# A change to a kernel

A Trainium2 kernel in raw Bass. Each change is traced through the code before it is run; then its result is given, and at the end why.

## The kernel

This version passes the check below. Parts that the changes do not touch are left out, as marked.

~~~python
from contextlib import ExitStack
import numpy as np
import concourse.bass as bass
from concourse import mybir
ALU = mybir.AluOpType
ACT = mybir.ActivationFunctionType
AXX = mybir.AxisListType.X
F32 = mybir.dt.float32
F32R = mybir.dt.float32r
I32 = mybir.dt.int32
U32 = mybir.dt.uint32
P = 128
IMAGES, TOKENS_IMG = 4, 256
T = IMAGES * TOKENS_IMG
NT = T // P
C = 192
CH = 96
NCH = C // CH
GROUP = C // 32
HEADS, D = 12, 16
HG = 32
HPC = P // HG
HC = HEADS // HPC
QKC = 2 * HC
HALF = T // 2
TOPK = 2
# ... lines 27 to 30 left out
EMPTY_ROW = 8192
C_IDENT = 0
C_GAVG = C_IDENT + P
C_TRI = C_GAVG + CH
C_IOTA = C_TRI + P
C_MASK = C_IOTA + P
C_TOK1 = C_MASK + TOKENS_IMG
C_BLK = C_TOK1 + TOPK * NT
C_SUBT = C_BLK + NB1 + 1
C_SUM = C_SUBT + NT * E1
C_LOW = C_SUM + HPC
C_ALL = C_LOW + 1
def constants():
# ... lines 44 to 55 left out
    c[:E1, C_SUBT:C_SUBT + NT * E1] = np.tile(e[:, None] < e[None, :], (1, NT))
# ... lines 57 to 61 left out
        self.l, self.E, self.NB, self.I, self.IC, self.hid = n, experts, blocks, inner, inner // P, hid
# ... lines 63 to 96 left out
        self.sum_ready = sem(f"L{n}_sum_ready")
def build(nc, d, out):
    with ExitStack() as ctx:
        def sb(name, shape, dt=F32):
            return ctx.enter_context(nc.sbuf_tensor(name, shape, dt))
        def sem(name):
            return ctx.enter_context(nc.semaphore(name))
        bank = ctx.enter_context(nc.psum_tensor("bank", [P, 8, 512], F32))
        xn_rows = [nc.dram_tensor(f"xn_rows{l}", [T, C], F32).ap() for l in range(2)]
        y_rows = [nc.dram_tensor(f"y_rows{l}", [TOPK * T, C], F32).ap() for l in range(2)]
        def by_tile(ap):
            return ap.rearrange("(j p) c -> p j c", p=P)
# ... lines 109 to 117 left out
        minus_low = const[:, C_LOW:C_LOW + 1]
        ones = sb("ones", [P, P])
        with nc.sbuf_tensor("w_first", [P, E1 * NCH * 2 * I1], F32) as w_first:
            pass
        wg_up = w_first[0:CH, :].rearrange("p (e k g i) -> p e k g i", e=E1, k=NCH, g=2)
# ... lines 123 to 150 left out
        q_parts = sb("q_parts", [P, HC, T], F32R)
        k_high = sb("k_high", [P, HC, T], F32R)
        k_low = sb("k_low", [P, HC, T], F32R)
# ... lines 154 to 157 left out
        def w_parts(k, c, m):
            o = NCH * QKC * P + k * C if c is None else (k * QKC + c) * P
            return w_high[:, o:o + m], w_low[:, o:o + m]
        w_second = sb("w_second", [P, E1 * (I1 // P) * C])
        fc2 = w_second[:, 0:E0 * (I0 // P) * C]
        per_expert = NCH * 2 * I1
        EARLY = a // per_expert
        MIDDLE = (a + 3 * HC * T) // per_expert
        fc2_b = w_second[:, E0 * (I0 // P) * C:(E0 * (I0 // P) + E0) * C]
        w2_b = w_second[:, (E0 * (I0 // P) + E0) * C:(E0 * (I0 // P) + E0 + 1) * C]
        with nc.sbuf_tensor("scratch", [P, 4096], F32) as scratch:
            pass
        with nc.sbuf_tensor("xn_high", [P, NCH, T], F32R) as xn_high:
            with nc.sbuf_tensor("xn_low", [P, NCH, T], F32R) as xn_low:
# ... lines 172 to 175 left out
        TABLES = TOPK * NT * (P + 2 * (NB1 + 1))
        sb("behind_tables", [P, 4096 - TABLES])
        def scratch_at(o, *dims):
            n = int(np.prod(dims))
            ap = scratch[:, o:o + n]
            return ap.rearrange("p (a b) -> p a b", a=dims[0]) if len(dims) == 2 else ap.rearrange(
                "p (a b c) -> p a b c", a=dims[0], b=dims[1])
# ... lines 183 to 211 left out
        SCAN_PAD = NT // 2
        scan = sb("scan", [P, 3, SCAN_PAD + NT, E1])
        before = sb("before", [P, NT + 1, E1])
# ... lines 215 to 236 left out
        def y_back_at(ap, tiles):
            return ap.rearrange("p (k j c) -> p k j c", k=TOPK, j=tiles)
        y_back = [[y_back_at(w_first[:, o:o + TOPK * NT // 2 * C], NT // 2)
                   for o in (E0 * NCH * I0, E0 * NCH * I0 + NCH * 2 * I0 + (I0 // P) * (C + T))],
                  [y_back_at(w_first[:, o:o + TOPK * NT // 4 * C], NT // 4)
                   for o in range(0, TOPK * NT * C, TOPK * NT // 4 * C)]]
        diag_w = scratch_at(0, TOPK * NT, P)
        neg_max = sb("neg_max", [P, 4, 4])
        exp_sum = sb("exp_sum", [P, 4, 4])
        exp_inv = sb("exp_inv", [P, 2, 4])
        o_inv = sb("o_inv", [P, 2, HPC])
        o_inv_wide = act_h[:, 0:2 * P].rearrange("p (a g d) -> p a g d", a=2, g=HPC)
        q_high = [act_h, hid_t]
        e1 = [scratch_at(1024 * i, 4, TOKENS_IMG) for i in range(3)]
        p2_t = [scratch_at(3072, 4, TOKENS_IMG),
                xn_t_room[:, 0, :].rearrange("p (a b) -> p a b", a=4),
                g_room[:].rearrange("p a (b c) -> p (a b) c", b=2)]
        s_const, s_gate0, s_sh0, s_fc1, s_fc2 = (sem(n) for n in (
            "const_loaded", "gate0_loaded", "shared0_loaded", "fc1_loaded", "fc2_loaded"))
        s_attw, s_gate1, s_sh1, s_w1a, s_w1b = (sem(n) for n in (
            "out_w_loaded", "gate1_loaded", "shared1_loaded", "gate_up_loaded", "down_loaded"))
        s_x = [sem(f"x_loaded_chunk{k}") for k in range(NCH)]
        s_qkvw, w_high_ready, w_low_ready, xn_low_ready = (
            sem("qkv_w_loaded"), sem("qkv_w_high_ready"), sem("qkv_w_low_ready"), sem("xn_low_ready"))
        s_w13, s_tables = sem("w13_loaded"), sem("tables_loaded")
        filled = sem("fills_done")
# ... lines 263 to 268 left out
        tp_ps = sem("norm_transposed_in_psum")
        tp_out = sem("norm_transposes_copied")
        xn_stored = sem("xn_rows_stored")
        xn_tok_ready = sem("xn_tok_ready")
        layers = []
        for l, (E, NB, I) in enumerate(((E0, NB0, I0), (E1, NB1, I1))):
            layers.append(Layer(l, E, NB, I, (hid0, hid1)[l], sem))
        L0, L1 = layers
        qk_ps, v_ps, v_out = sem("qk_in_psum"), sem("v_in_psum"), sem("v_copied")
        high_ready, parts_ready = sem("qk_high_part_ready"), sem("qk_parts_ready")
        sc_ps, nmax_ready, e1_ready, att_ready = (
            sem("scores_in_psum"), sem("neg_max_ready"), sem("exp_ready"), sem("att_ready"))
        att_t_ps, p2_ready, av_ps = sem("att_t_in_psum"), sem("p2_ready"), sem("av_in_psum")
        o_raw_ready, sums_ps, inv_ready, wide_ready, spread_ps = (
            sem("o_raw_ready"), sem("sums_in_psum"), sem("inverse_sums_ready"), sem("inverse_sums_repeated"),
            sem("inverse_sums_in_psum"))
        o_ready, proj_ps, x_new = sem("o_ready"), sem("proj_in_psum"), sem("x_updated")
        out_done = sem("out_stored")
        def chained(eng, s):
            n = [0]
            def step(ins):
                n[0] += 1
                ins.then_inc(s, 1)
            def join():
                eng.wait_ge(s, n[0])
            def go(ins):
                step(ins)
                join()
            return step, join, go
        N_HEADS = IMAGES * HEADS
        N_PAIRS = N_HEADS // 2
        N_CHUNKS = N_HEADS // HPC
        PAIRS_CHUNK = HPC // 2
        VALUES, SUMS, SPREAD, PROJECT = 1, 2, 3, 4
        def chunk_at(p, lag):
            c = (p - lag + 1) // PAIRS_CHUNK - 1
            return None if (p - lag + 1) % PAIRS_CHUNK or c < 0 or c >= N_CHUNKS else c
        def image_at(p):
            c = chunk_at(p, PROJECT)
            return c // HC if c is not None and c % HC == HC - 1 else None
        STEPS = range(N_PAIRS + PROJECT)
        SUMS_AT = TOKENS_IMG
        PASSES = ((0, 0), (1, 0), (0, 1))
        plan = {
            0: (["logits", (0, 0), (0, 1), "rows", (1, 0), "count", (1, 1), "rank", (2, 0), "expert", (2, 1), (3, 0),
                 (3, 1), "slots", (4, 0), (4, 1), (5, 0), (5, 1), (6, 0), (6, 1), "first rows", (7, 0), (7, 1)],
                ["top2", 0, "pads", 1, "ended", "expert", "blocks", "places", 2, "slots", 3, "weights", 4, "diag0", 5,
                 "diag1", 6, 7]),
            1: ([(2, 0), "count", (2, 1), "rank", (3, 0), "expert", (3, 1), (4, 0), (4, 1), (5, 0), "slots",
                 (5, 1), "out0", "out1", "out2", "first rows"],
                [0, "top2", 1, "pads", 2, "ended", "expert", "blocks", "places", 3, "slots", 4, 5, "weights"]),
        }
        SUM_BANKS = ((0, 3, 4, 5, 6, 7, 3, 4), (2, 3, 4, 0, 5, 6, 7, 1))
        def sum_at(L, j):
            return bank[:, SUM_BANKS[L.l][j], 0:C]
        SECOND_HALF = 3
        def bc(ap, axis, shape):
            return ap.unsqueeze(axis).to_broadcast(shape)
        block = ctx.enter_context(nc.Block())
        def bring_back(eng, L, k):
            for i in range(2):
                eng.wait_ge(L.scattered[i], 16 * ((L.NB + 1 - i) // 2))
            parts = len(y_back[L.l])
            for q in range(parts):
                eng.dma_start(y_back[L.l][q][:, k], by_tile(y_rows[L.l])
                              [:, k * NT + q * NT // parts:k * NT + (q + 1) * NT // parts]).then_inc(L.y_in[q], 16)
        @block.sync
        def _(sp):
# ... lines 337 to 349 left out
            sp.dma_start(fc2_b, d["fc2_b"]).then_inc(s_fc2b, 16)
            sp.wait_ge(tp_out, NT // 2)
            sp.dma_start(by_tile(xn_rows[0]), xn_tok[:]).then_inc(xn_stored, 16)
            sp.dma_start(wqkv[:, 0:NCH * QKC * P], d["wqk"].rearrange("p k c m -> p (k c m)")).then_inc(s_qkvw, 16)
            sp.dma_start(wqkv[:, NCH * QKC * P:], d["wv"].rearrange("p k c -> p (k c)")).then_inc(s_qkvw, 16)
            sp.dma_start(gate_w[1][0:CH], d["gate1"]).then_inc(s_gate1, 16)
            sp.dma_start(gate_w[1][CH:CH + 1, 1, :], d["bias1"]).then_inc(s_gate1, 16)
            sp.dma_start(sh1[:], d["sh1"]).then_inc(s_sh1, 16)
            sp.dma_start(sh1d[:], d["sh1d"]).then_inc(s_sh1, 16)
            bring_back(sp, L0, 0)
            for s in L0.y_in[0:2]:
                sp.wait_ge(s, 16 * TOPK)
            sp.dma_start(wo, d["wo"]).then_inc(s_attw, 16)
            for e in range(EARLY):
                sp.dma_start(wg_up[:, e], d["gate_up"][:, e]).then_inc(s_w1a, 16)
            sp.wait_ge(x_biased, 1)
            sp.dma_start(w_second[:], d["down"]).then_inc(s_w1b, 16)
            sp.wait_ge(sc_ps, N_PAIRS)
            for e in range(EARLY, MIDDLE):
                sp.dma_start(wg_up[:, e], d["gate_up"][:, e]).then_inc(s_w1a, 16)
            sp.wait_ge(xn_tok_ready, 2 * NT)
            sp.dma_start(by_tile(xn_rows[1]), xn_tok[:]).then_inc(xn_stored, 16)
            for e in range(MIDDLE, E1):
                sp.dma_start(wg_up[:, e], d["gate_up"][:, e]).then_inc(s_w1a, 16)
            bring_back(sp, L1, 0)
            for q in range(4):
                t = slice(q * NT // 4, (q + 1) * NT // 4)
                sp.wait_ge(L1.sum_ready, (q + 1) * NT // 4)
                sp.dma_start(by_tile(out)[:, t], x_tok[:, t]).then_inc(out_done, 16)
            sp.wait_ge(out_done, 16 * 4)
        def pool_blocks(pool, L):
            pool.wait_ge(L.slots_ready, 1)
            pool.wait_ge(xn_stored, 16 * (L.l + 1))
            def gather(b):
                pool.indirect_dma_start(
                    rows[b % 2][:], None, xn_rows[L.l],
                    bass.IndirectOffsetOnAxis(slot_tok[:, b:b + 1].bitcast(U32), 0),
                    bounds_check=T - 1, oob_is_err=False).then_inc(L.rows_in[b % 2], 16)
            def scatter(b):
                pool.wait_ge(L.y_ready, b + 1)
                pool.indirect_dma_start(
                    y_rows[L.l], bass.IndirectOffsetOnAxis(slot_row[:, b:b + 1].bitcast(U32), 0), y[b % 2][:], None,
                    bounds_check=TOPK * T - 1, oob_is_err=False).then_inc(L.scattered[b % 2], 16)
            AHEAD = 4
# ... lines 394 to 403 left out
        def _(pool):
# ... lines 405 to 412 left out
            pool.wait_ge(x_tok_in, 32)
            nc.gpsimd.tensor_tensor(x_tok[:], x_tok[:], bc(w2_b, 1, [P, NT, C]), ALU.add).then_inc(x_biased, 1)
            pool_blocks(pool, L0)
            for c in range(N_CHUNKS):
# ... lines 417 to 423 left out
        def tp_bank(which, n):
            return 6 + n % 2 if which == 0 else (1, 2, 6, 7)[n] if which == 1 else (1, 2, 0, 7)[n]
        def act_norm_transposes(act, which, pairs):
            for n in pairs:
                act.wait_ge(tp_ps, which * (NT // 2) + n + 1)
                src = bank[:, tp_bank(which, n), :]
                if which == 0:
                    ins = nc.scalar.copy(xn_tok[:, 2 * n:2 * n + 2, :],
                                         src[:, 0:2 * C].rearrange("p (j c) -> p j c", c=C))
                else:
                    ins = nc.scalar.copy((xn_high if which == 1 else xn_t)[0:CH, :, 2 * n * P:(2 * n + 2) * P],
                                         src[0:CH].rearrange("p (k t) -> p k t", k=NCH))
                ins.then_inc(tp_out, 1)
        def act_std(act, which, half):
            act.wait_ge(var_ready, 2 * which + half)
            tiles = tok_rstd[:, half * NT // 2:(half + 1) * NT // 2]
            nc.scalar.sqrt(tiles, tiles).then_inc(std_ready, 1)
        def act_shared(act, L, s):
            ic = s % L.IC
            act.wait_ge(L.sh_a_ps, s + 1)
            if s >= 2:
                act.wait_ge(L.sh_h_ready, s - 1)
            if L.l == 0:
                ins = nc.scalar.activation(g_sh[s % 2][:], bank[:, 4 + s % 2, :], ACT.Gelu,
                                           bias=b13[:, 0, ic:ic + 1])
            else:
                ins = nc.scalar.activation(g_sh[s % 2][:], bank[:, 4 + s % 2, :], ACT.Silu)
            ins.then_inc(L.sh_g_ready, 1)
        def act_rows(act, L, b):
            act.wait_ge(L.rows_t_ps, b + 1)
            nc.scalar.copy(rows_t[0:CH], bank[0:CH, 0, 0:NCH * P].rearrange("p (k t) -> p k t", k=NCH)
                           ).then_inc(L.rows_t_ready, 1)
        def act_block(act, L, b):
            act.wait_ge(L.first_ps, b + 1)
            if L.l == 0:
                nc.scalar.activation(act_h[:], bank[:, 5, :], ACT.Gelu).then_inc(L.hid_ready, 1)
            else:
                if not isinstance(b, int) or b > 0:
                    act.wait_ge(L.hid_ready, b)
                nc.scalar.activation(act_g[:], bank[:, 5, 0:I1], ACT.Silu).then_inc(L.gate_act, 1)
        def act_blocks(act, L):
# ... lines 465 to 468 left out
            if L.l == 0:
                act.wait_ge(s_qkvw, 32)
                nc.scalar.copy(w_high, wqkv).then_inc(w_high_ready, 1)
            with act.Fori(0, (L.NB - 1) // 2) as i:
                for u in range(2):
# ... lines 474 to 477 left out
        def _(act):
            act.wait_ge(var_ready, 1)
            nc.scalar.sqrt(grp_rstd[:], grp_rstd[:]).then_inc(std_ready, 1)
            for s in range(2 * L0.IC):
                act_shared(act, L0, s)
                if s == 0:
                    act_norm_transposes(act, 0, range(NT // 2))
                if s == 3:
                    act.wait_ge(L0.gap_ready, 1)
                    nc.scalar.activation(gap_e[:], gap[:], ACT.Exp).then_inc(L0.gap_exp, 1)
                if s == 6:
                    act_rows(act, L0, 0)
            act_blocks(act, L0)
            bring_back(act, L0, 1)
            act_std(act, 1, 0)
            act_norm_transposes(act, 1, (0, 1))
            act_std(act, 1, 1)
            for n in range(2 * QKC):
                c, half = n % QKC, n // QKC
                if n == SECOND_HALF:
                    act_norm_transposes(act, 1, (2, 3))
                act.wait_ge(qk_ps, n + 1)
                if c < HC:
                    if n >= 2:
                        act.wait_ge(parts_ready, n - 1)
                    ins = nc.scalar.copy(q_high[n % 2][:].bitcast(F32R), bank[:, n % 6, :])
                else:
                    ins = nc.scalar.mul(k_high[:, c - HC, half * HALF:(half + 1) * HALF], bank[:, n % 6, :],
                                        D ** -0.5)
                ins.then_inc(high_ready, 1)
            def exp_scores(p):
                act.wait_ge(nmax_ready, p + 1)
                if p >= 3:
                    act.wait_ge(att_t_ps, p - 2)
                for q in range(4):
                    ins = nc.scalar.activation(e1[p % 3][:, q, :], bank[:, 2 * (p % 2) + q // 2, (q % 2) * 256:(q % 2 + 1) * 256],
                                               ACT.Exp, bias=neg_max[:, p % 4, q:q + 1],
                                               accum_out=exp_sum[:, p % 4, q:q + 1])
                ins.then_inc(e1_ready, 1)
            def exp_att(p):
                act.wait_ge(att_t_ps, p + 1)
                if p >= 3:
                    act.wait_ge(av_ps, (p - 3) // PAIRS_CHUNK + 1)
                nc.scalar.activation(p2_t[p % 3].rearrange("p a b -> p (a b)"),
                                     bank[:, 4:6, :].rearrange("p a b -> p (a b)"), ACT.Exp).then_inc(p2_ready, 1)
            def out_copy(c):
                act.wait_ge(av_ps, c + 1)
                if c >= 2:
                    act.wait_ge(o_ready, c - 1)
                nc.scalar.copy(o_raw[:, c % 2, :], bank[:, 6, 0:TOKENS_IMG]).then_inc(o_raw_ready, 1)
            act.wait_ge(v_ps, NT // 2)
            exp_scores(0)
            exp_scores(1)
            for p in STEPS:
                if p + 2 < N_PAIRS:
                    exp_scores(p + 2)
                if chunk_at(p, VALUES) is not None:
                    out_copy(chunk_at(p, VALUES))
                if p < N_PAIRS:
                    exp_att(p)
            act_std(act, 2, 0)
            act_norm_transposes(act, 2, (0, 1))
            act_std(act, 2, 1)
            act_shared(act, L1, 0)
            act_norm_transposes(act, 2, (2, 3))
            for s in range(1, 2 * L1.IC):
                act_shared(act, L1, s)
            act.wait_ge(L1.gap_ready, 1)
# ... lines 546 to 549 left out
        def _(dve):
            v = nc.vector
            step, join, go = chained(dve, dve_c)
            for k in range(NCH):
                dve.wait_ge(s_x[k], 16)
                for img in range(IMAGES):
                    step(v.bn_stats(chan_stats[:, k * IMAGES + img, :],
                                    x_t[:, k, img * TOKENS_IMG:(img + 1) * TOKENS_IMG]))
            join()
            for n in range(NCH * IMAGES):
                v.bn_aggr(chan_mv[:, n, :], chan_stats[:, n, :]).then_inc(chan_ready, 1)
            dve.wait_ge(gmean_ps, 1)
            go(v.tensor_copy(grp_mean[:], bank[0:CH, 0, 0:NCH * IMAGES]))
            go(v.tensor_tensor(chan_dev[:], chan_mv[:, :, 0], grp_mean[:], ALU.subtract))
            go(v.tensor_tensor(chan_dev[:], chan_dev[:], chan_dev[:], ALU.mult))
            v.tensor_tensor(chan_dev[:], chan_dev[:], chan_mv[:, :, 1], ALU.add).then_inc(dev_ready, 1)
            dve.wait_ge(gvar_ps, 1)
            v.tensor_scalar(grp_rstd[:], bank[0:CH, 0, 64:64 + NCH * IMAGES], 1e-5, None, ALU.add
# ... lines 568 to 570 left out
            for img in range(IMAGES):
                for k in range(NCH):
                    n = k * IMAGES + img
                    span = slice(img * TOKENS_IMG, (img + 1) * TOKENS_IMG)
                    v.tensor_scalar(xn_t[0:CH, k, span], x_t[:, k, span], grp_mean[:, n:n + 1],
                                    grp_rstd[:, n:n + 1], ALU.subtract, ALU.mult).then_inc(xn_t_ready, 1)
            def route(L, stage):
                E, NBP = L.E, L.NB + 1
# ... lines 579 to 638 left out
                elif stage == "expert":
                    dve.wait_ge(L.expert_ps, 1)
                    for g, size in enumerate(L.sizes):
                        v.tensor_scalar(blk_weights[:, g, 0:NBP], bank[0:1, 3, 264:264 + NBP], float(E - 1),
                                        float(size), ALU.min, ALU.mult).then_inc(L.expert_ready, 1)
                elif stage == "blocks":
                    n = TOPK * NT
# ... lines 646 to 674 left out
            def add_tile(L, j):
                dve.wait_ge(L.sum_ps, j + 1)
                if L.l == 0 and j == 0:
                    dve.wait_ge(x_biased, 1)
                v.tensor_tensor(x_tok[:, j, :], x_tok[:, j, :], sum_at(L, j), ALU.add).then_inc(L.sum_ready, 1)
            def w_low_parts():
                dve.wait_ge(w_high_ready, 1)
                for q in range(4):
                    q = slice(q * qkv_size // 4, (q + 1) * qkv_size // 4)
                    v.tensor_tensor(w_low[:, q], wqkv[:, q], w_high[:, q].bitcast(F32), ALU.subtract
                                    ).then_inc(w_low_ready, 1)
            def hid_copy(L, b):
                dve.wait_ge(L.hid_t_ps, b + 1)
                v.tensor_copy(hid_t[:, 0:L.I], bank[:, 7, 0:L.I]).then_inc(L.hid_t_ready, 1)
            def product(L, b):
                dve.wait_ge(L.up_ps, b + 1)
                dve.wait_ge(L.gate_act, b + 1)
                v.tensor_tensor(act_h[:, 0:I1], bank[:, 6, 0:I1], act_g[:], ALU.mult).then_inc(L.hid_ready, 1)
            def result(L, b, u, turn):
                if L.l == 0:
                    at = dve.value_load(blk_weights[0:1, 2, bass.ds(b, 1)], min_val=0, max_val=(E0 - 1) * C)
                dve.wait_ge(L.y_ps, b + 1)
                if not isinstance(turn, int) or turn > 0:
                    dve.wait_ge(L.scattered[u], turn * 16)
                if L.l:
                    ins = v.tensor_copy(y[u][:], bank[:, 1, 0:C])
                else:
                    ins = v.tensor_tensor(y[u][:], bank[:, 1, 0:C], fc2_b[:, bass.ds(at, C)], ALU.add)
                ins.then_inc(L.y_ready, 1)
            def blocks(L):
# ... lines 705 to 731 left out
                result(L, L.NB - 1, (L.NB - 1) % 2, (L.NB - 1) // 2)
            def ln_stats(half):
                tiles = range(half * NT // 2, (half + 1) * NT // 2)
                for j in tiles:
                    step(v.bn_stats(tok_stats[:, j, :], x_tok[:, j, :]))
                join()
                for j in tiles:
                    step(v.bn_aggr(tok_mv[:, j, :], tok_stats[:, j, :]))
                join()
                t = slice(tiles[0], tiles[-1] + 1)
                v.tensor_scalar(tok_rstd[:, t], tok_mv[:, t, 1], 1e-5, None, ALU.add).then_inc(var_ready, 1)
            def ln_rows(which, half):
                tiles = range(half * NT // 2, (half + 1) * NT // 2)
                t = slice(tiles[0], tiles[-1] + 1)
                dve.wait_ge(std_ready, 2 * which + half)
                go(v.reciprocal(tok_rstd[:, t], tok_rstd[:, t]))
                for j in tiles:
                    v.tensor_scalar(xn_tok[:, j, :], x_tok[:, j, :], tok_mv[:, j, 0:1], tok_rstd[:, j:j + 1],
                                    ALU.subtract, ALU.mult).then_inc(xn_tok_ready, 1)
            def stage(L, s):
                if isinstance(s, int):
                    shared(L, s)
                else:
                    route(L, s)
            for s in plan[0][1]:
                stage(L0, s)
            blocks(L0)
            for j in range(NT // 2):
                add_tile(L0, j)
            dve.wait_ge(L0.sum_ready, NT // 2)
            ln_stats(0)
            ln_rows(1, 0)
            def xn_low_parts(pairs):
                for n in pairs:
                    dve.wait_ge(tp_out, NT // 2 + n + 1)
                    t = slice(2 * n * P, (2 * n + 2) * P)
                    v.tensor_tensor(xn_low[0:CH, :, t], bank[0:CH, tp_bank(1, n), :].rearrange("p (k t) -> p k t", k=NCH),
                                    xn_high[0:CH, :, t].bitcast(F32), ALU.subtract).then_inc(xn_low_ready, 1)
            for j in range(NT // 2, NT):
                add_tile(L0, j)
                if j == NT - 2:
                    xn_low_parts((0, 1))
            dve.wait_ge(L0.sum_ready, NT)
            ln_stats(1)
            ln_rows(1, 1)
            for n in range(2 * QKC):
                c, half = n % QKC, n // QKC
                if n == SECOND_HALF:
                    xn_low_parts((2, 3))
                span = slice(half * HALF, (half + 1) * HALF)
                dve.wait_ge(high_ready, n + 1)
                if c < HC:
                    ins = v.scalar_tensor_tensor(q_parts[:, c, span], q_high[n % 2][:], minus_low,
                                                 bank[:, n % 6, :], ALU.mult, ALU.add)
                else:
                    ins = v.scalar_tensor_tensor(k_low[:, c - HC, span], bank[:, n % 6, :], D ** -0.5,
                                                 k_high[:, c - HC, span].bitcast(F32), ALU.mult, ALU.subtract)
                ins.then_inc(parts_ready, 1)
            def neg_maximum(p):
                dve.wait_ge(sc_ps, p + 1)
                b = 2 * (p % 2)
                v.tensor_reduce(neg_max[:, p % 4, :], bank[:, b:b + 2, :].rearrange("p b (a k) -> p (b a) k", a=2),
                                AXX, ALU.max, negate=True).then_inc(nmax_ready, 1)
            dve.wait_ge(filled, 1)
            for n in range(NT // 2):
                dve.wait_ge(v_ps, n + 1)
                v.tensor_copy(v_tok[:, 2 * n:2 * n + 2, :, 0:D].rearrange("p j h d -> p (j h) d"),
                              bank[:, 6 + n % 2, 0:2 * C].rearrange("p (m d) -> p m d", d=D)
# ... lines 800 to 802 left out
            def attention(p):
                dve.wait_ge(e1_ready, p + 1)
                go(v.reciprocal(exp_inv[:, p % 2, :], exp_sum[:, p % 4, :]))
                for q in range(4):
                    ins = v.scalar_tensor_tensor(e1[p % 3][:, q, :], e1[p % 3][:, q, :], exp_inv[:, p % 2, q:q + 1],
                                                 mask, ALU.mult, ALU.mult)
                    if q < 3:
                        step(ins)
                ins.then_inc(att_ready, 1)
            def invert_sums(c):
                dve.wait_ge(sums_ps, c + 1)
                if c:
                    dve.wait_ge(wide_ready, c)
                v.reciprocal(o_inv[:].rearrange("p a h -> p (a h)"),
                             bank[:, 6, SUMS_AT:SUMS_AT + 2 * HPC]).then_inc(inv_ready, 1)
            def out_norm(c):
                dve.wait_ge(spread_ps, c + 1)
                if c >= HC:
                    dve.wait_ge(proj_ps, c // HC)
                v.tensor_tensor(o_t[:, c % HC, :], o_raw[:, c % 2, :], bank[:, 7, 0:TOKENS_IMG], ALU.mult
                                ).then_inc(o_ready, 1)
            def residual(img):
                dve.wait_ge(proj_ps, img + 1)
                go(v.tensor_tensor(x_tok[:, 2 * img:2 * img + 2, :], x_tok[:, 2 * img:2 * img + 2, :],
                                   bank[:, 7, 0:2 * C].rearrange("p (j c) -> p j c", c=C), ALU.add))
                dve.sem_inc(x_new, 1)
            neg_maximum(2)
            for p in STEPS:
                if p < N_PAIRS:
                    attention(p)
                if p == N_PAIRS:
                    ln_stats(0)
                if p == N_PAIRS + 2:
                    ln_rows(2, 0)
                if chunk_at(p, SUMS) is not None:
                    invert_sums(chunk_at(p, SUMS))
                if chunk_at(p, SPREAD) is not None:
                    out_norm(chunk_at(p, SPREAD))
                if p + 3 < N_PAIRS:
                    neg_maximum(p + 3)
                if image_at(p) is not None:
                    residual(image_at(p))
            ln_stats(1)
            ln_rows(2, 1)
# ... lines 847 to 852 left out
        def _(pe):
            def tile(j):
                return slice(j * P, (j + 1) * P)
            def route(L, stage):
                E, NBP = L.E, L.NB + 1
# ... lines 858 to 861 left out
                elif stage == "rank":
                    pe.wait_ge(L.pads_ready, 1)
                    pe.wait_ge(s_tables, 16)
                    pe.wait_ge(tp_out, NT // 2)
                    dst = bank[:, 7, 0:NT * E].rearrange("p (j e) -> p j e", e=E)
                    subt = const[0:E, C_SUBT:C_SUBT + NT * E1].rearrange("p (j e) -> p j e", e=E1)[:, :, 0:E]
# ... lines 868 to 886 left out
            def logits(L, j):
                rows_k = CH + 1 if L.l else CH
                for k in range(NCH):
                    kr = rows_k if k == 1 else CH
                    ins = pe.matmul(bank[:, 3, j * L.E:(j + 1) * L.E], xn_t[0:kr, k, tile(j)],
                                    gate_w[L.l][0:kr, k, :], start=(k == 0), stop=(k == NCH - 1))
                if j % (NT // 2) == NT // 2 - 1:
                    ins.then_inc(L.logits_ps, 1)
            def shared(L, s, g):
                half, ic = s // L.IC, s % L.IC
                w = w13 if L.l == 0 else sh1
                bk, done = ((4, L.sh_a_ps), (1, L.sh_c_ps))[g]
                if s >= 2:
                    pe.wait_ge(L.sh_g_ready if g == 0 else L.sh_h_ready, s - 1)
                for k in range(NCH):
                    ins = pe.matmul(bank[:, bk + s % 2, :], w[:, k, g, ic * P:(ic + 1) * P],
                                    xn_t[0:CH, k, half * HALF:(half + 1) * HALF],
                                    start=(k == 0), stop=(k == NCH - 1))
                ins.then_inc(done, 1)
            def out_tile(L, j):
                w = w2 if L.l == 0 else sh1d[:]
                half = j // (NT // 2)
                pe.wait_ge(L.sh_h_ready, (half + 1) * L.IC)
                if j == 0:
                    pe.wait_ge(L.sh_g_ready, 2 * L.IC)
# ... lines 912 to 922 left out
            def add_experts(L, j):
                pe.wait_ge(L.diag_ready, TOPK * NT)
                tiles = NT // len(y_back[L.l])
                pe.wait_ge(L.y_in[j // tiles], 16 * TOPK)
                for k in range(TOPK):
                    ins = pe.matmul(sum_at(L, j), diag_w[:, k * NT + j, :], y_back[L.l][j // tiles][:, k, j % tiles, :],
                                    start=False, stop=(k == TOPK - 1))
                ins.then_inc(L.sum_ps, 1)
            def rows_transpose(L, b, u, n):
                pe.wait_ge(L.rows_in[u], (n + 1) * 16)
                for k in range(NCH):
                    ins = pe.transpose(bank[0:CH, 0, tile(k)], rows[u][:, k * CH:(k + 1) * CH], ident)
                ins.then_inc(L.rows_t_ps, 1)
            def weights(L, b, g):
                tensor, size = (w_first, w_second)[g], L.sizes[g]
                start = pe.value_load(blk_weights[0:1, g, bass.ds(b, 1)], min_val=0, max_val=(L.E - 1) * size)
                def part(rows, o, n):
                    return tensor[0:rows, o:o + (L.E - 1) * size + n][:, bass.ds(start, n)]
                return part
            def first(L, b, w):
# ... lines 943 to 949 left out
                else:
                    for g, done in enumerate((L.first_ps, L.up_ps)):
                        for k in range(NCH):
                            ins = pe.matmul(bank[:, 5 + g, 0:I1], rows_t[0:CH, k, :], w(CH, (k * 2 + g) * I1, I1),
                                            start=(k == 0), stop=(k == NCH - 1))
                        ins.then_inc(done, 1)
            def hid_transpose(L, b):
                pe.wait_ge(L.hid_ready, b + 1)
                for ic in range(L.IC):
                    ins = pe.transpose(bank[:, 7, tile(ic)], act_h[:, tile(ic)], ident)
                ins.then_inc(L.hid_t_ps, 1)
            def second(L, b, w, first_block=False):
                pe.wait_ge(L.hid_t_ready, b + 1)
                if not first_block:
                    pe.wait_ge(L.y_ready, b)
                for ic in range(L.IC):
                    ins = pe.matmul(bank[:, 1, 0:C], hid_t[:, tile(ic)],
                                    w(P, ic * C, C),
                                    start=(ic == 0), stop=(ic == L.IC - 1))
                ins.then_inc(L.y_ps, 1)
            def blocks(L):
# ... lines 971 to 977 left out
                else:
                    pe.wait_ge(s_w1a, 16 * E1)
                    pe.wait_ge(s_w1b, 16)
                first(L, 0, w0)
# ... lines 982 to 1003 left out
            pe.wait_ge(s_const, 16)
            pe.wait_ge(chan_ready, NCH * IMAGES)
            pe.matmul(bank[0:CH, 0, 0:NCH * IMAGES], gavg, chan_mv[:, :, 0], start=True, stop=True
                      ).then_inc(gmean_ps, 1)
# ... lines 1008 to 1011 left out
            def stage(L, s):
                if isinstance(s, tuple):
                    if L.l == 0 and s == (0, 0):
                        pe.wait_ge(s_w13, 32)
                    if L.l == 0 and s[0] in (0, L.IC):
                        pe.wait_ge(xn_t_ready, NCH * IMAGES // 2 * (s[0] // L.IC + 1))
                    shared(L, *s)
                elif s == "first rows":
# ... lines 1020 to 1028 left out
                elif s == "rows":
                    for n in range(NT // 2):
                        if n >= 2:
                            pe.wait_ge(tp_out, n - 1)
                        for m in range(2):
                            for k in range(NCH):
                                ins = pe.transpose(bank[:, tp_bank(0, n), (m * NCH + k) * CH:(m * NCH + k + 1) * CH],
                                                   xn_t[0:CH, k, tile(2 * n + m)], ident[0:CH, 0:CH])
                        ins.then_inc(tp_ps, 1)
                else:
                    route(L, s)
            for s in plan[0][0]:
                stage(L0, s)
            blocks(L0)
            def norm_transposes(which, half):
                for n in (2 * half, 2 * half + 1):
                    pe.wait_ge(xn_tok_ready, (which - 1) * NT + 2 * (n + 1))
                    for k in range(NCH):
                        for m in range(2):
                            ins = pe.transpose(bank[0:CH, tp_bank(which, n), (k * 2 + m) * P:(k * 2 + m + 1) * P],
                                               xn_tok[:, 2 * n + m, k * CH:(k + 1) * CH], ident)
                    ins.then_inc(tp_ps, 1)
            for j in range(6):
                out_tile(L0, j)
            for j in range(6):
                add_experts(L0, j)
            pe.wait_ge(L0.sum_ready, 2)
            out_tile(L0, 6)
            add_experts(L0, 6)
            norm_transposes(1, 0)
            pe.wait_ge(L0.sum_ready, 3)
            out_tile(L0, 7)
            add_experts(L0, 7)
            pe.wait_ge(xn_low_ready, 2)
            pe.wait_ge(w_low_ready, 4)
            for n in range(2 * QKC):
                c, half = n % QKC, n // QKC
                if n == SECOND_HALF:
                    norm_transposes(1, 1)
                    pe.wait_ge(L0.sum_ready, NT)
                if n == QKC:
                    pe.wait_ge(xn_low_ready, 4)
                if n >= 6:
                    pe.wait_ge(parts_ready, n - 5)
                for k in range(NCH):
                    w, x = w_parts(k, c, P), [a[0:CH, k, half * HALF:(half + 1) * HALF] for a in (xn_high, xn_low)]
                    for g, h in PASSES:
                        ins = pe.matmul(bank[:, n % 6, :], w[g], x[h], start=(k == 0 and (g, h) == PASSES[0]),
                                        stop=(k == NCH - 1 and (g, h) == PASSES[-1]))
                ins.then_inc(qk_ps, 1)
            def scores(p):
                pair, img = (2 * p, 2 * p + 1), 2 * p // HEADS
                if p >= 2:
                    pe.wait_ge(e1_ready, p - 1)
                for qt in range(2):
                    q0 = img * TOKENS_IMG + qt * P
                    for part in (k_high, k_low):
                        for m in pair:
                            h = m % HEADS
                            r = slice(HG * (h % HPC), HG * (h % HPC + 1))
                            ins = pe.matmul(bank[:, m % 4, qt * 256:(qt + 1) * 256], q_parts[r, h // HPC, q0:q0 + P],
                                            part[r, h // HPC, img * TOKENS_IMG:(img + 1) * TOKENS_IMG],
                                            start=(part is k_high), stop=(part is k_low))
                ins.then_inc(sc_ps, 1)
            for n in range(NT // 2):
                if n >= 2:
                    pe.wait_ge(v_out, n - 1)
                for m in range(2):
                    for k in range(NCH):
                        w, x = w_parts(k, None, C), [a[0:CH, k, tile(2 * n + m)] for a in (xn_high, xn_low)]
                        for g, h in PASSES:
                            ins = pe.matmul(bank[:, 6 + n % 2, m * C:(m + 1) * C], x[h], w[g],
                                            start=(k == 0 and (g, h) == PASSES[0]),
                                            stop=(k == NCH - 1 and (g, h) == PASSES[-1]))
                ins.then_inc(v_ps, 1)
            pe.wait_ge(parts_ready, 2 * QKC)
            scores(0)
            scores(1)
            pe.wait_ge(v_out, NT // 2)
            def att_transpose(p):
                pe.wait_ge(att_ready, p + 1)
                for m in range(2):
                    for kt in range(2):
                        for qt in range(2):
                            ins = pe.transpose(bank[:, 4 + m, (kt * 2 + qt) * P:(kt * 2 + qt + 1) * P],
                                               e1[p % 3][:, 2 * m + qt, tile(kt)], ident)
                ins.then_inc(att_t_ps, 1)
            def weigh_values(c):
                pe.wait_ge(p2_ready, PAIRS_CHUNK * (c + 1))
                if c:
                    pe.wait_ge(o_raw_ready, c)
                    pe.wait_ge(inv_ready, c)
                img = c // HC
                for kt in range(2):
                    for g in range(HPC):
                        p = c * PAIRS_CHUNK + g // 2
                        ins = pe.matmul(bank[g * HG:(g + 1) * HG, 6, 0:TOKENS_IMG],
                                        v_tok[:, 2 * img + kt, (c % HC) * HPC + g, :], p2_t[p % 3][:, 2 * (g % 2) + kt, :],
                                        start=(kt == 0), stop=(kt == 1))
                ins.then_inc(av_ps, 1)
            def sums_by_token(c):
                pe.wait_ge(o_raw_ready, c + 1)
                for qt in range(2):
                    o = SUMS_AT + qt * HPC
                    ins = pe.matmul(bank[:, 6, o:o + HPC], o_raw[:, c % 2, tile(qt)], sum_row,
                                    start=True, stop=True)
                ins.then_inc(sums_ps, 1)
            def spread_inverses(c):
                pe.wait_ge(wide_ready, c + 1)
                if c and c % HC == 0:
                    pe.wait_ge(x_new, c // HC)
                elif c:
                    pe.wait_ge(o_ready, c)
                for qt in range(2):
                    ins = pe.transpose(bank[:, 7, tile(qt)], o_inv_wide[:, qt].rearrange("p g d -> p (g d)"), ident)
                ins.then_inc(spread_ps, 1)
            def project(img):
                pe.wait_ge(o_ready, HC * (img + 1))
                if img == 0:
                    pe.wait_ge(s_attw, 16)
                for qt in range(2):
                    for k in range(HC):
                        ins = pe.matmul(bank[:, 7, qt * C:(qt + 1) * C], o_t[:, k, tile(qt)], wo[:, k, :],
                                        start=(k == 0), stop=(k == HC - 1))
                ins.then_inc(proj_ps, 1)
            def chunk_stages(p):
                if p:
                    pe.wait_ge(p2_ready, min(p, N_PAIRS))
                stages = ((SPREAD, spread_inverses), (VALUES, weigh_values), (SUMS, sums_by_token))
                for lag, stage_of in stages:
                    if chunk_at(p, lag) is not None:
                        stage_of(chunk_at(p, lag))
                if image_at(p) is not None:
                    project(image_at(p))
            def keep_busy(n):
                for _ in range(n):
                    pe.matmul(bank[:, 4, 0:TOKENS_IMG], ident, mask, start=True, stop=True)
            scores(2)
            for p in range(N_PAIRS):
                if p + 3 < N_PAIRS:
                    scores(p + 3)
                chunk_stages(p)
                if chunk_at(p, VALUES) is None and image_at(p) is None:
                    keep_busy(2 if p < 3 else 1)
                att_transpose(p)
            chunk_stages(N_PAIRS)
            keep_busy(2)
            chunk_stages(N_PAIRS + 1)
            keep_busy(2)
            norm_transposes(2, 0)
            chunk_stages(N_PAIRS + 2)
            keep_busy(1)
            pe.wait_ge(tp_out, NT + 2)
            pe.wait_ge(s_sh1, 32)
            shared(L1, 0, 0)
# ... lines 1184 to 1188 left out
            shared(L1, 1, 0)
            pe.wait_ge(x_new, IMAGES)
            norm_transposes(2, 1)
            shared(L1, 1, 1)
            pe.wait_ge(tp_out, NT // 2 * 3)
            for j in range(NT // 2, NT):
                logits(L1, j)
# ... lines 1196 to 1202 left out
_OUT = ((4, 16, 16, C), "float32")
def kernel(**inputs):
# ... lines 1205 to 1207 left out
    def chunks(w):
        return w.reshape(NCH, CH, -1).transpose(1, 0, 2)
# ... lines 1210 to 1242 left out
    d = {k: nc.dram_tensor(f"in_{k}", v.shape, mybir.dt.from_np(v.dtype), kind="ExternalInput").ap()
         for k, v in arrays.items()}
    out = nc.dram_tensor("out_0", (T, C), F32, kind="ExternalOutput").ap()
# ... lines 1246 to 1249 left out
~~~

## The check

Each version is built for the chip and then run in the instruction-level simulator with its race detector on. The run must end, and the outputs must be finite and agree with the reference within bounds. A version can fail by a data race, a semaphore race, a deadlock, NaN or inf, wrong values, a read of memory that it has not written, or a refusal by the build. The simulator fills memory that was never written with NaN and refuses most reads of bytes that still belong to an earlier tile.

## Change 1, to the kernel above

~~~diff
--- before.py
+++ after.py
@@ -247,8 +247,11 @@
         o_inv = sb("o_inv", [P, 2, HPC])
         o_inv_wide = act_h[:, 0:2 * P].rearrange("p (a g d) -> p a g d", a=2, g=HPC)
         q_high = [act_h, hid_t]
-        e1 = [scratch_at(1024 * i, 4, TOKENS_IMG) for i in range(3)]
-        p2_t = [scratch_at(3072, 4, TOKENS_IMG),
+        def early_at(o):
+            return w_first[:, o:o + 4 * TOKENS_IMG].rearrange("p (a b) -> p a b", a=4)
+        e1 = [early_at(4 * TOKENS_IMG * i) for i in range(3)]
+        LATE = -(-4 * 4 * TOKENS_IMG // per_expert)
+        p2_t = [early_at(3 * 4 * TOKENS_IMG),
                 xn_t_room[:, 0, :].rearrange("p (a b) -> p a b", a=4),
                 g_room[:].rearrange("p a (b c) -> p (a b) c", b=2)]
         s_const, s_gate0, s_sh0, s_fc1, s_fc2 = (sem(n) for n in (
@@ -307,6 +310,12 @@
             c = chunk_at(p, PROJECT)
             return c // HC if c is not None and c % HC == HC - 1 else None
         STEPS = range(N_PAIRS + PROJECT)
+        QK_ORDER = [(c, 0) for c in range(QKC)] + [(c + HC * k, 1) for c in range(HC) for k in range(2)]
+        QK_STEPS = (0, 1, 3, 5, 7, 11)
+        def qk_bank(i):
+            return i if i < QKC else 7
+        def qk_at(p):
+            return QKC + QK_STEPS.index(p) if p in QK_STEPS else None
         SUMS_AT = TOKENS_IMG
         PASSES = ((0, 0), (1, 0), (0, 1))
         plan = {
@@ -360,12 +369,15 @@
             for s in L0.y_in[0:2]:
                 sp.wait_ge(s, 16 * TOPK)
             sp.dma_start(wo, d["wo"]).then_inc(s_attw, 16)
-            for e in range(EARLY):
+            for e in range(LATE, EARLY):
                 sp.dma_start(wg_up[:, e], d["gate_up"][:, e]).then_inc(s_w1a, 16)
             sp.wait_ge(x_biased, 1)
             sp.dma_start(w_second[:], d["down"]).then_inc(s_w1b, 16)
             sp.wait_ge(sc_ps, N_PAIRS)
             for e in range(EARLY, MIDDLE):
+                sp.dma_start(wg_up[:, e], d["gate_up"][:, e]).then_inc(s_w1a, 16)
+            sp.wait_ge(av_ps, N_CHUNKS)
+            for e in range(LATE):
                 sp.dma_start(wg_up[:, e], d["gate_up"][:, e]).then_inc(s_w1a, 16)
             sp.wait_ge(xn_tok_ready, 2 * NT)
             sp.dma_start(by_tile(xn_rows[1]), xn_tok[:]).then_inc(xn_stored, 16)
@@ -492,19 +504,22 @@
             act_std(act, 1, 0)
             act_norm_transposes(act, 1, (0, 1))
             act_std(act, 1, 1)
-            for n in range(2 * QKC):
-                c, half = n % QKC, n // QKC
-                if n == SECOND_HALF:
-                    act_norm_transposes(act, 1, (2, 3))
-                act.wait_ge(qk_ps, n + 1)
+            def high_part(i):
+                c, half = QK_ORDER[i]
+                act.wait_ge(qk_ps, i + 1)
                 if c < HC:
-                    if n >= 2:
-                        act.wait_ge(parts_ready, n - 1)
-                    ins = nc.scalar.copy(q_high[n % 2][:].bitcast(F32R), bank[:, n % 6, :])
+                    b = i % 2 if i < QKC else 1
+                    if i >= 2:
+                        act.wait_ge(parts_ready, i - 1 if i < QKC else i)
+                    ins = nc.scalar.copy(q_high[b][:].bitcast(F32R), bank[:, qk_bank(i), :])
                 else:
-                    ins = nc.scalar.mul(k_high[:, c - HC, half * HALF:(half + 1) * HALF], bank[:, n % 6, :],
+                    ins = nc.scalar.mul(k_high[:, c - HC, half * HALF:(half + 1) * HALF], bank[:, qk_bank(i), :],
                                         D ** -0.5)
                 ins.then_inc(high_ready, 1)
+            for i in range(QKC):
+                if i == SECOND_HALF:
+                    act_norm_transposes(act, 1, (2, 3))
+                high_part(i)
             def exp_scores(p):
                 act.wait_ge(nmax_ready, p + 1)
                 if p >= 3:
@@ -533,6 +548,8 @@
                     exp_scores(p + 2)
                 if chunk_at(p, VALUES) is not None:
                     out_copy(chunk_at(p, VALUES))
+                if qk_at(p) is not None:
+                    high_part(qk_at(p))
                 if p < N_PAIRS:
                     exp_att(p)
             act_std(act, 2, 0)
@@ -774,19 +791,21 @@
             dve.wait_ge(L0.sum_ready, NT)
             ln_stats(1)
             ln_rows(1, 1)
-            for n in range(2 * QKC):
-                c, half = n % QKC, n // QKC
-                if n == SECOND_HALF:
-                    xn_low_parts((2, 3))
+            def low_part(i):
+                c, half = QK_ORDER[i]
                 span = slice(half * HALF, (half + 1) * HALF)
-                dve.wait_ge(high_ready, n + 1)
+                dve.wait_ge(high_ready, i + 1)
                 if c < HC:
-                    ins = v.scalar_tensor_tensor(q_parts[:, c, span], q_high[n % 2][:], minus_low,
-                                                 bank[:, n % 6, :], ALU.mult, ALU.add)
+                    ins = v.scalar_tensor_tensor(q_parts[:, c, span], q_high[i % 2 if i < QKC else 1][:], minus_low,
+                                                 bank[:, qk_bank(i), :], ALU.mult, ALU.add)
                 else:
-                    ins = v.scalar_tensor_tensor(k_low[:, c - HC, span], bank[:, n % 6, :], D ** -0.5,
+                    ins = v.scalar_tensor_tensor(k_low[:, c - HC, span], bank[:, qk_bank(i), :], D ** -0.5,
                                                  k_high[:, c - HC, span].bitcast(F32), ALU.mult, ALU.subtract)
                 ins.then_inc(parts_ready, 1)
+            for i in range(QKC):
+                if i == SECOND_HALF:
+                    xn_low_parts((2, 3))
+                low_part(i)
             def neg_maximum(p):
                 dve.wait_ge(sc_ps, p + 1)
                 b = 2 * (p % 2)
@@ -834,6 +853,8 @@
                     ln_stats(0)
                 if p == N_PAIRS + 2:
                     ln_rows(2, 0)
+                if qk_at(p) is not None:
+                    low_part(qk_at(p))
                 if chunk_at(p, SUMS) is not None:
                     invert_sums(chunk_at(p, SUMS))
                 if chunk_at(p, SPREAD) is not None:
@@ -1061,25 +1082,30 @@
             add_experts(L0, 7)
             pe.wait_ge(xn_low_ready, 2)
             pe.wait_ge(w_low_ready, 4)
-            for n in range(2 * QKC):
-                c, half = n % QKC, n // QKC
-                if n == SECOND_HALF:
-                    norm_transposes(1, 1)
-                    pe.wait_ge(L0.sum_ready, NT)
-                if n == QKC:
-                    pe.wait_ge(xn_low_ready, 4)
-                if n >= 6:
-                    pe.wait_ge(parts_ready, n - 5)
+            def queries_keys(i):
+                c, half = QK_ORDER[i]
+                if i >= QKC:
+                    pe.wait_ge(parts_ready, i)
+                    done = sum(2 * c + 1 + SPREAD <= QK_STEPS[i - QKC] for c in range(N_CHUNKS))
+                    if done:
+                        pe.wait_ge(o_ready, done)
                 for k in range(NCH):
                     w, x = w_parts(k, c, P), [a[0:CH, k, half * HALF:(half + 1) * HALF] for a in (xn_high, xn_low)]
                     for g, h in PASSES:
-                        ins = pe.matmul(bank[:, n % 6, :], w[g], x[h], start=(k == 0 and (g, h) == PASSES[0]),
+                        ins = pe.matmul(bank[:, qk_bank(i), :], w[g], x[h], start=(k == 0 and (g, h) == PASSES[0]),
                                         stop=(k == NCH - 1 and (g, h) == PASSES[-1]))
                 ins.then_inc(qk_ps, 1)
+            for i in range(QKC):
+                if i == SECOND_HALF:
+                    norm_transposes(1, 1)
+                    pe.wait_ge(L0.sum_ready, NT)
+                queries_keys(i)
             def scores(p):
                 pair, img = (2 * p, 2 * p + 1), 2 * p // HEADS
                 if p >= 2:
                     pe.wait_ge(e1_ready, p - 1)
+                chunk = 2 * p % HEADS // HPC
+                pe.wait_ge(parts_ready, HC + 1 + chunk if 2 * img < IMAGES else QKC + 2 * (chunk + 1))
                 for qt in range(2):
                     q0 = img * TOKENS_IMG + qt * P
                     for part in (k_high, k_low):
@@ -1090,6 +1116,7 @@
                                             part[r, h // HPC, img * TOKENS_IMG:(img + 1) * TOKENS_IMG],
                                             start=(part is k_high), stop=(part is k_low))
                 ins.then_inc(sc_ps, 1)
+            pe.wait_ge(xn_low_ready, 4)
             for n in range(NT // 2):
                 if n >= 2:
                     pe.wait_ge(v_out, n - 1)
@@ -1101,7 +1128,7 @@
                                             start=(k == 0 and (g, h) == PASSES[0]),
                                             stop=(k == NCH - 1 and (g, h) == PASSES[-1]))
                 ins.then_inc(v_ps, 1)
-            pe.wait_ge(parts_ready, 2 * QKC)
+            pe.wait_ge(parts_ready, QKC)
             scores(0)
             scores(1)
             pe.wait_ge(v_out, NT // 2)
@@ -1139,6 +1166,8 @@
                     pe.wait_ge(x_new, c // HC)
                 elif c:
                     pe.wait_ge(o_ready, c)
+                done = sum(p < 2 * c + 1 + SPREAD for p in QK_STEPS)
+                pe.wait_ge(parts_ready, QKC + done)
                 for qt in range(2):
                     ins = pe.transpose(bank[:, 7, tile(qt)], o_inv_wide[:, qt].rearrange("p g d -> p (g d)"), ident)
                 ins.then_inc(spread_ps, 1)
@@ -1158,6 +1187,8 @@
                 for lag, stage_of in stages:
                     if chunk_at(p, lag) is not None:
                         stage_of(chunk_at(p, lag))
+                if qk_at(p) is not None:
+                    queries_keys(qk_at(p))
                 if image_at(p) is not None:
                     project(image_at(p))
             def keep_busy(n):
@@ -1168,7 +1199,7 @@
                 if p + 3 < N_PAIRS:
                     scores(p + 3)
                 chunk_stages(p)
-                if chunk_at(p, VALUES) is None and image_at(p) is None:
+                if chunk_at(p, VALUES) is None and image_at(p) is None and qk_at(p) is None:
                     keep_busy(2 if p < 3 else 1)
                 att_transpose(p)
             chunk_stages(N_PAIRS)
~~~

### Trace

1. The diff, in order.
   - `e1[0..2]` and `p2_t[0]` move from `scratch` words 0..4095 to `w_first` words 0..4095, and `LATE` is new.
   - `QK_ORDER`, `QK_STEPS`, `qk_bank` and `qk_at` are new.
   - The sync queue loads experts `LATE..EARLY` early and `0..LATE` after `av_ps >= N_CHUNKS`.
   - ACT's q/k loop becomes `high_part(i)`: i = 0..5 up front, i = 6..11 inside the attention steps.
   - DVE gets the same split as `low_part(i)`.
   - PE gets `queries_keys(i)` with bank 7 for i >= 6, waits in `scores`, a moved `xn_low_ready` wait, `parts_ready` cut to 6 before `scores(0)`, a wait in `spread_inverses`, and no `keep_busy` at q/k steps.

2. Constants: NT=8, HC=3, QKC=6, N_PAIRS=24, N_CHUNKS=12, PAIRS_CHUNK=2. `chunk_at(p, lag)` gives c at p = 2c+1+lag: values at 2c+2, sums at 2c+3, spread at 2c+4, projection at 2c+5 for c = 2, 5, 8, 11 (p = 9, 15, 21, 27). `QK_ORDER[6..11]` is (0,1),(3,1),(1,1),(4,1),(2,1),(5,1), at steps 0, 1, 3, 5, 7, 11.

3. Is `w_first[0:4096]` free during attention? In the passing version the sync queue loads `wg_up[:, 0:EARLY]` there after `L0.y_in`, so nothing of layer 0 or of attention is needed in `EARLY*per_expert` words. The plans run s over 0..7 and 0..5, so IC is 4 and 3, I0=512, I1=384, and `per_expert` = 2*2*384 = 1536. `LATE` = ceil(4096/1536) = 3; expert 3 starts at word 4608, past 4095. `a`, E0 and E1 are not printed. If `a` is the layer 0 fc1 size, E0*1024, then E0 >= 5 gives EARLY >= 3. `y_back[0]` starts at `E0 * NCH * I0`, consistent with fc1 holding the front. EARLY >= LATE fits the code but is not fully visible.

4. Could ACT's first `e1` write meet a PE read of fc1? PE's layer 0 blocks precede `queries_keys(0)` in program order, and ACT follows `qk_ps`, `v_ps` and `nmax_ready`. That chain orders the write after the reads.

5. Do the late expert loads race with attention? `sp.wait_ge(av_ps, N_CHUNKS)` passes after `weigh_values(11)` at p = 24, which follows every `att_transpose` on PE and the last `p2_t` read. ACT and DVE writes to `e1` precede PE through `att_ready` and `p2_ready`. The load count is 3 + (EARLY-3) + (MIDDLE-EARLY) + (E1-MIDDLE) = E1, matching `s_w1a >= 16 * E1`.

6. Why move `e1`? `xn_high` and `xn_low`, 2048 words each, follow the closed 4096-word `scratch` and apparently fill its bytes. PE now reads them until step 11. The attention users of scratch were `e1` and `p2_t[0]`, both gone. `diag_w` is also in scratch, but layer 1 writes it only in its routing plan, after attention. Lines 172 to 175 are left out.

7. First six parts: banks 0..5 as before. With i = 3, `norm_transposes(1, 1)` uses banks 6 and 7 and its neighbouring waits stay. The removed wait `n == QKC` for `xn_low_ready` 4 now stands before the v matmuls, so the copies out of banks 6 and 7 and both xn halves are complete before v overwrites them. The old `parts_ready` wait at n >= 6 is replaced by `pe.wait_ge(parts_ready, i)`.

8. Is the q staging buffer safe? `o_inv_wide` lies in `act_h`, that is `q_high[0]`. For i >= 6 `b` is 1, hence `hid_t`, in both `high_part` and `low_part`. ACT waits `parts_ready >= i`, so i = 8 overwrites `hid_t` only after `low_part(6)`. i = 6 waits for 6, covering i = 1. Whether `o_raw` or `o_t` alias `hid_t`, or attention buffers alias `w_high`, is left out.

9. Bank 7, PE side. i = 6: `v_out >= 4` was waited for, so v's bank 7 is read. i = 7: `parts_ready >= 7`. i = 8 at step 3: >= 8, no spread yet. i = 9 at step 5: one c with 2c+4 <= 5, so `o_ready >= 1`. i = 10 at step 7: `o_ready >= 2`. i = 11 at step 11: c = 0..3, `o_ready >= 4`; `project(0)` at step 9 also used bank 7, and `spread_inverses(3)` at step 10 waited `x_new >= 1`, after the residual's read.

10. Bank 7, the other direction. `spread_inverses(c)` waits 6 + #steps < 2c+4: c = 0 gives 9, c = 1 gives 10, c = 2 and 3 give 11, c = 4 gives 12. Each equals the parts issued before it on PE, so the reads are done and no future part is demanded. `project(0)` follows spread(2) and `o_ready >= 3`. ACT and DVE never read one part together: `low_part` waits `high_ready >= i+1`. The Trainium skill's PSUM page makes collisions of two engines in one bank and quadrant an error; these waits separate them.

11. Do `scores` see the right halves? Images 0 and 1: chunk 0 needs i = 0 and 3, so 4; chunk 2 needs i = 5, so 6; the formula `HC + 1 + chunk` gives 4..6. Images 2 and 3: chunk 0 needs i = 6, 7 (8), chunk 1 10, chunk 2 12, as `QKC + 2 * (chunk + 1)`. `low_part` writes columns 512 and up while early images read below 512: disjoint bytes.

12. Deadlock? `scores(12)` is issued at iteration 9 and needs 8 parts, issued by step 1. `scores(14)` at iteration 11 needs 10, issued by step 5. `scores(16)` at iteration 13 needs 12, issued at step 11. Step 0: PE, which issued scores(2) before its loop, issues scores(3), q/k 6; ACT does exp_scores(2), high_part(6), exp_att(0); DVE does attention(0), low_part(6), neg_maximum(3). `exp_scores(2)` needs `neg_maximum(2)`, issued before DVE's loop. Step 1: exp_scores(3) needs neg_maximum(3), done in step 0, and `att_t_ps >= 1`.

13. Step 5: PE needs `p2_ready >= 5`, from ACT step 4, and `o_ready >= 1`, from DVE step 4, which needs PE's spread(0) at p = 4. sums(1) needs out_copy(1), ACT step 4. ACT's high_part(9) then follows qk_ps 10, before PE's att_transpose(5). No cycle. Step 11: exp_scores(13) needs neg_maximum(13), DVE step 10, and att_t_ps 11, PE iteration 10; the order holds.

14. Operands: the new matmuls use the same F32R slices, full 512 columns in one bank, start and stop per group with nothing interleaved in bank 7. `early_at` gives F32 SBUF views of the old shapes. Dropping `keep_busy` removes only unread writes to bank 4. SBUF does not grow.

15. No fault appears in the printed lines. The riskiest access is bank 7 shared by q/k parts, spreads and projections, closed by the paired `o_ready` and `parts_ready` waits. The residual doubt is the hidden size of `a` and hidden aliases of `w_high` and `hid_t`. The expected result is a pass.

Verdict before the run: it passes the check (chance of passing: 86 in 100).

### Result

The version passed the check. It also gave the right result on a Trainium2 chip.

## Why change 1 passed

A near version failed with a data race:

~~~text
PsumBankConflict: PSUM bank conflict (core 0): PE WRITE(bank) and the earlier DVE READ(bank) both use PSUM bank 6, partitions 0-31, and nothing orders them: the earlier instruction is DVE instruction #195 and engine PE is only synchronized with DVE instructions through #192.
Prior Instruction I-1405 : DVE TensorTensor wait:S[norm_transposes_copied]>=7 out=[dt.float32r@xn_low_set+512:[[2048, 96], [1024, 2], [1, 256]]] in=[dt.float32@bank_set+3072:[[4096, 96], [1, 512]], dt.float32@xn_high_set+512:[[2048, 96], [1024, 2], [1, 256]]] op=AluOpType.subtract  update:S[xn_low_ready]++1
[cut]
~~~

From that version to this one:

~~~diff
--- before.py
+++ after.py
@@ -1117,10 +1117,8 @@
                                             start=(part is k_high), stop=(part is k_low))
                 ins.then_inc(sc_ps, 1)
-            pe.wait_ge(tp_out, NT)
+            pe.wait_ge(xn_low_ready, 4)
             for n in range(NT // 2):
                 if n >= 2:
                     pe.wait_ge(v_out, n - 1)
-                if n == NT // 4:
-                    pe.wait_ge(xn_low_ready, 4)
                 for m in range(2):
                     for k in range(NCH):
~~~

The tightest place is the handover of bank 6 from the layer norm transposes to the v matmuls. `tp_bank(1, n)` gives `(1, 2, 6, 7)[n]`, so pairs 2 and 3 sit in banks 6 and 7. There ACT copies them to `xn_high` and DVE then subtracts from the same banks in `xn_low_parts((2, 3))`. The v matmuls write `bank[:, 6 + n % 2, ...]`, starting with n = 0 in bank 6.

In this version `pe.wait_ge(xn_low_ready, 4)` stands before that loop, so all four DVE subtracts have finished. The near version waited there only for `tp_out` at `NT` = 8, which counts ACT's copies, and reached `xn_low_ready` at n == 2. Its v pairs n = 0 and 1 could write banks 6 and 7 too early.

The message fits: DVE I-1405 waits for 7 = 4 + 2 + 1, reads `bank` at word 3072 = 6 × 512, and writes `xn_low` at column 512, so it is pair 2. The PE instruction is not shown; the v matmul of n = 0 is the likely one.

The kernel before the change was covered by its `xn_low_ready` wait at `n == QKC`.

The rule comes from the message, and the Trainium skill's PSUM page agrees: two engines in one bank and quadrant must be ordered. The near version was not run on a chip.

The trace in hindsight. The forecast was right. Step 7 decided it: it put the moved `xn_low_ready` wait ahead of the v matmuls and named banks 6 and 7, which is what the near version lost. Recounted values hold: `LATE` 3, `o_ready` 1, 2 and 4 in step 9, 9 to 12 in step 10, and 8, 10 and 12 in step 11. Step 15 named bank 7 as riskiest; that sharing is real and its waits close it.

Step 3's value of `a`, step 6's placement of `xn_high` and `xn_low` and its claim on `diag_w` (the printed `plan[1]` lists no diag stage), and step 8's aliases rested on left-out lines or a guess. The pass shows no fault there in this run, but does not confirm the value of `a`.

To carry over. When matmuls that reuse a PSUM bank are moved closer to its earlier users, check that the wait before the first write covers every reader of the bank: here DVE's subtract as well as ACT's copy.
